# A change to a kernel

A Trainium2 kernel in raw Bass. Each change is traced through the code before it is run; then its result is given, and at the end why.

## The inputs

The reference program's inputs, by name, type and shape:

~~~text
L0_attn_x: float32 [1, 2048, 128]
L0_attn_Wqkv: float32 [128, 384]
L0_attn_bqkv: float32 [384]
L0_attn_Wout: float32 [128, 128]
L0_attn_bout: float32 [128]
L0_ffn_W_up: float32 [64, 1024]
L0_ffn_A_up: float32 [64, 64, 32]
L0_ffn_B_up: float32 [64, 64, 32]
L0_ffn_scale_up: float32 [1]
L0_ffn_bias_up: float32 [4096]
L0_ffn_W_down: float32 [64, 4096]
L0_ffn_A_down: float32 [64, 32, 64]
L0_ffn_B_down: float32 [64, 32, 64]
L0_ffn_scale_down: float32 [1]
L0_ffn_bias_down: float32 [1024]
L1_attn_W_in: float32 [512, 128]
L1_attn_conv_w: float32 [256, 1, 4]
L1_attn_conv_b: float32 [256]
L1_attn_W_B: float32 [64, 256]
L1_attn_W_C: float32 [256, 64]
L1_attn_D_param: float32 [256]
L1_attn_W_out: float32 [128, 256]
L1_attn_ln_gamma: float32 [128]
L1_attn_ln_beta: float32 [128]
L1_ffn_phi_w: float32 [2048, 128]
L1_ffn_phi_b: float32 [2048]
L1_ffn_expert_w: float32 [64, 128, 128]
L1_ffn_expert_b: float32 [64, 128]
~~~

## The kernel

This version passes the check below. Parts that the changes do not touch are left out, as marked.

~~~python
from contextlib import ExitStack
import numpy as np
import concourse.bass as bass
from concourse import mybir
F32 = mybir.dt.float32
BF16 = mybir.dt.bfloat16
I32 = mybir.dt.int32
U32 = mybir.dt.uint32
ALU = mybir.AluOpType
ACT = mybir.ActivationFunctionType
AX_X = mybir.AxisListType.X
P = 128
NEG = -1.0e30
EPS = 1e-5
class Count:
    def __init__(self, sem):
        self.sem, self.n = sem, 0
    def up(self, ins):
        ins.then_inc(self.sem, 1)
        self.n += 1
        return self.n
    def settle(self, eng):
        eng.wait_ge(self.sem, self.n)
# ... lines 24 to 26 left out
    def sb(self, name, shape, dt=F32):
        return self.ctx.enter_context(self.nc.sbuf_tensor(f"{self.tag}_{name}", shape, dt))
# ... lines 29 to 35 left out
class Norm:
# ... lines 37 to 48 left out
    def tile_stats(self, t, src):
        self.chain.up(self.nc.vector.bn_stats(self.stats[:, t, :], src))
    def variance(self, dve, t0=0, t1=None):
# ... lines 52 to 54 left out
        self.chain.settle(dve)
        me, mo, se, so = (st[:, t0:t1, k] for k in (1, 4, 2, 5))
        v.tensor_tensor(col(0), me, mo, ALU.add)
        v.tensor_tensor(col(1), me, mo, ALU.subtract)
        self.chain.up(v.tensor_tensor(col(3), se, so, ALU.add))
        self.chain.settle(dve)
        v.tensor_scalar(col(2), col(0), 0.5, None, ALU.mult)
        self.chain.up(v.scalar_tensor_tensor(out=col(4), in0=col(1), scalar=0.25, in1=col(1), op0=ALU.mult, op1=ALU.mult))
        self.chain.up(v.tensor_scalar(col(3), col(3), 1.0 / P, EPS, ALU.mult, ALU.add))
        self.chain.settle(dve)
        v.tensor_tensor(col(5), col(3), col(4), ALU.add).then_inc(self.var_ready, 1)
    def invert(self, dve, t0=0, t1=None, mark=0):
# ... lines 67 to 70 left out
        self.chain.up(v.reciprocal(col(6), col(7)))
        self.chain.settle(dve)
# ... lines 73 to 80 left out
    def scale(self, t, dst, src):
        return self.nc.vector.tensor_scalar(dst, src, self.tmp[:, 2, t:t + 1], self.tmp[:, 6, t:t + 1],
                                            ALU.subtract, ALU.mult)
def scale_on_dve(ln, dst, src):
    for t in ln.dve_tiles:
        ln.scale(t, dst(t), src(t)).then_inc(ln.by_dve, 1)
def scale_on_act(act, ln, dst, src):
    act.wait_ge(ln.factors, 1)
    for t in ln.act_tiles:
        ln.nc.scalar.activation(dst(t), src(t), ACT.Identity, bias=ln.tmp[:, 1, t:t + 1], scale=ln.tmp[:, 6, t:t + 1]).then_inc(ln.by_act, 1)
def tiles_scaled(eng, ln, n):
    eng.wait_ge(ln.by_dve, n // 2)
    eng.wait_ge(ln.by_act, n // 2)
def add_dve_tiles(dve, ln, x, y, done=None):
    for n, t in enumerate(ln.dve_tiles):
        dve.wait_ge(ln.by_dve, n + 1)
        ins = ln.nc.vector.tensor_tensor(x[:, t, :], x[:, t, :], y(t), ALU.add)
        if done is not None:
            ins.then_inc(done, 1)
def add_act_tiles(pool, ln, x, y, done=None):
    for n, t in enumerate(ln.act_tiles):
        pool.wait_ge(ln.by_act, n + 1)
        ins = ln.nc.gpsimd.tensor_tensor(x[:, t, :], x[:, t, :], y(t), ALU.add)
        if done is not None:
            ins.then_inc(done, 1)
def attention(nc, x, c, d):
    H, DH, T = 16, 8, 2048
    NT = T // P
# ... lines 109 to 114 stand in the diff
    CHUNKS = ((0, 512), (512, 1024), (1024, 1536), (1536, 2048))
    STACKS = ((0, 512), (512, 1024), (1024, 2048))
    GROUPS = ((0, 4), (4, 8), (8, NT))
    NCH = len(CHUNKS)
    scale = DH ** -0.5
    with ExitStack() as ctx:
        used = []
        a = Alloc(nc, ctx, "at", used)
        psum = a.ps("psum", [P, 8, 512])
        SN, ST, PV, MISC = 0, 3, 6, 7
        qs = a.sb("q_stack", [P, NP, NW * P], BF16)
        ks = a.sb("k_stack", [P, NP, (NT + 2) * P], BF16)
        v9 = a.sb("v_and_one", [P, NT + 2, H, DH + 1])
        a_t = a.sb("attn_t", [P, NW * P])
        wqkv = a.sb("wqkv", [P, 3 * P])
        bqk = a.sb("bqk", [P, 2])
        bv = a.sb("bv", [P, 1])
        wout = a.sb("wout", [P, P])
        bout = a.sb("bout", [1, P])
        bias = a.sb("bias_row", [1, P])
        one = a.sb("one_row", [1, P])
        xn = a.sb("xn", [P, NT, P])
        y = xn
        xt = a.sb("xt", [P, T])
        rest = a.sb("rest", [P, 2, 2, 512])
# ... lines 140 to 147 stand in the diff
        rec = a.sb("rec", [P, H])
        attn = a.sb("attn", [P, H, DH])
        o_sb = a.sb("values_t", [P, NG, P])
        ln, ln_y = Norm(nc, a, "ln_x", NT), Norm(nc, a, "ln_y", NT)
        x_loaded = [a.sem(f"x_loaded_{k}") for k in range(len(GROUPS))]
        ident_loaded, qk_loaded, out_loaded = a.sem("ident_loaded"), a.sem("qk_loaded"), a.sem("out_loaded")
        pads, ones_filled, flags_filled, rows_in, v9_filled = (a.sem(k) for k in ("pads", "ones_filled", "flags_filled", "rows_in", "v9_filled"))
        consts, pv_zeroed = a.sem("consts"), a.sem("pv_zeroed")
        tp_done, xt_ready, q_done, k_done, v_done, hi_ready, rest_ready, mid_ready, low_ready, v_ready = (a.sem(k) for k in (
            "tp_psum", "xt_ready", "q_psum", "k_psum", "v_psum", "hi_ready", "rest_ready", "mid_ready", "low_ready", "v_ready"))
        stacked = [a.sem(f"stacked_{k}") for k in range(len(STACKS))]
        bias_done, bias_ready = a.sem("bias_psum"), a.sem("bias_ready")
        sn_done, sn_free, nch, mt_done, mt_ready = (a.sem(k) for k in ("sn_psum", "sn_free", "neg_max_chain", "mt_psum", "mt_ready"))
        nm_in = [a.sem(f"nm_in_{k}") for k in range(2)]
        st_done, exp_done, sel_done, pv_done, o_ready, on_done, rec_ready, norm_done, at_done, at_ready, y_ready = (a.sem(k) for k in (
            "st_psum", "exp_done", "sel_done", "pv_psum", "values_sbuf", "values_psum", "rec_ready", "norm_done", "at_psum", "at_ready", "y_ready"))
        misc_bf = psum[0:3 * H, MISC, 0:64].bitcast(BF16)
        head = lambda m, i: (m % 2, 2 * (m // 2) + i)
        def nat_unit(w, m):
            s = w - 2
            return NU * w + m + max(0, s - 3) + (1 if s >= 3 and m >= 2 else 0)
        def proj_unit(t):
            return min(NU * (t + 5) + 2, NU * NW) + t
        proj_at = {proj_unit(t): t for t in range(NT)}
        def slot_free(pe, n):
            if n < 3:
# ... lines 174 to 176 left out
            else:
                pe.wait_ge(sn_free, n - 2 - sum(k <= n - 3 for k in proj_at))
        with nc.Block() as block:
            @block.sync
            def _(sp):
                rows = d["x"].rearrange("(t p) c -> p t c", p=P)
                sp.dma_start(x[:, 0:4, :], rows[:, 0:4, :]).then_inc(x_loaded[0], 16)
# ... lines 184 to 186 left out
                for k in (1, 2):
                    t0, t1 = GROUPS[k]
                    sp.dma_start(x[:, t0:t1, :], rows[:, t0:t1, :]).then_inc(x_loaded[k], 16)
# ... lines 190 to 195 left out
                for half in range(2):
                    p0 = 64 * half
                    sp.dma_start(ks[p0 + FLAG:p0 + FLAG + 1, :, :], flags[:, :].unsqueeze(1).broadcast_to([1, NP, (NT + 2) * P])).then_inc(rows_in, 16)
                    sp.dma_start(ks[p0 + PARTS:p0 + PARTS + 3, :, :], ones[:, :].unsqueeze(1).broadcast_to([3, NP, (NT + 2) * P])).then_inc(rows_in, 16)
                    sp.dma_start(qs[p0 + FLAG:p0 + FLAG + 1, :, :], ones[0:1, 0:NW * P].unsqueeze(1).broadcast_to([1, NP, NW * P])).then_inc(rows_in, 16)
                def stack(group, kind):
                    r0, r1 = STACKS[group]
                    sp.wait_ge({"h": hi_ready, "m": mid_ready, "l": low_ready}[kind], 2 * r1 // 512)
                    for which, (dst, terms, pad) in enumerate(((qs, TERMS_Q, 64), (ks, TERMS_K, P))):
                        for n, k in enumerate(terms):
                            if k == kind:
                                for half in range(2):
                                    p0 = 64 * half + DH * n
                                    sp.dma_start(dst[p0:p0 + DH, :, pad + r0:pad + r1], part[k][64 * half:64 * half + 64, which, r0:r1]).then_inc(stacked[group], 16)
                def maxima_in(w):
                    sp.wait_ge(mt_ready, w + 1)
                    for half in range(2):
                        p0 = 64 * half + PARTS
                        sp.dma_start(qs[p0:p0 + 3, :, w * P:w * P + P], m_t[24 * half:24 * half + 24, w % 2, :]).then_inc(nm_in[w % 2], 16)
                for kind in "hml":
                    stack(0, kind)
                stack(1, "h")
                maxima_in(0)
                stack(1, "m")
                stack(1, "l")
                maxima_in(1)
                for n, kind in enumerate("hml"):
                    stack(2, kind)
                    maxima_in(2 + n)
                for w in range(5, NW):
                    maxima_in(w)
            @block.gpsimd
            def _(g):
                nc.gpsimd.memset(flags[:, P:(NT + 1) * P], 0.0)
                nc.gpsimd.memset(flags[:, 0:P], NEG)
                nc.gpsimd.memset(flags[:, (NT + 1) * P:], NEG).then_inc(flags_filled, 1)
                nc.gpsimd.memset(qs[:, :, 0:64], 0.0)
                nc.gpsimd.memset(qs[:, :, NT * P + 64:], 0.0)
                nc.gpsimd.memset(ks[:, :, 0:P], 0.0)
                nc.gpsimd.memset(ks[:, :, (NT + 1) * P:], 0.0).then_inc(pads, 1)
                ch = Count(consts)
                nc.gpsimd.memset(one[:, :], 1.0)
                nc.gpsimd.memset(c["identb"][:, :], 0.0)
                ch.up(nc.gpsimd.memset(mask[:, :], 0.0))
# ... lines 240 to 248 stand in the diff
                        nc.gpsimd.affine_select(out=e[:, gr, :, 0, :], in_=e[:, gr, :, 0, :], compare_op=ALU.is_ge,
                                                fill=0.0, base=0, pattern=[[0, GH], [-1, P]], channel_multiplier=1)
                        nc.gpsimd.affine_select(out=e[:, gr, :, 1, :], in_=e[:, gr, :, 1, :], compare_op=ALU.is_ge,
                                                fill=0.0, base=0, pattern=[[0, GH], [1, P]], channel_multiplier=-1).then_inc(sel_done, 1)
                for n, t in enumerate((14, 15)):
                    g.wait_ge(ln_y.by_act, n + 1)
                    nc.gpsimd.tensor_tensor(x[:, t, :], x[:, t, :], y[:, t, :], ALU.add)
            @block.vector
            def _(dve):
                v = nc.vector
                v.memset(v9[:, :, :, :], 1.0).then_inc(v9_filled, 1)
                v.memset(ones[:, :], 1.0).then_inc(ones_filled, 1)
                def scale_x(t0, t1):
                    for t in range(t0, t1, 2):
                        ln.scale(t, xn[:, t, :], x[:, t, :]).then_inc(ln.by_dve, 1)
                def stats(k):
                    dve.wait_ge(x_loaded[k], 16)
                    for t in range(*GROUPS[k]):
                        ln.tile_stats(t, x[:, t, :])
                    ln.variance(dve, *GROUPS[k])
                def split(ch):
                    r0, r1 = CHUNKS[ch]
                    n = r1 - r0
                    for w in range(2):
                        src = psum[:, (2, 4)[w] + ch % 2, 0:n]
                        dve.wait_ge(hi_ready, 2 * ch + w + 1)
                        if ch >= 2:
                            dve.wait_ge(low_ready, 2 * ch + w - 3)
                        v.scalar_tensor_tensor(out=rest[:, ch % 2, w, 0:n], in0=src, scalar=bqk[:, w:w + 1], in1=part["h"][:, w, r0:r1],
                                               op0=ALU.add, op1=ALU.subtract).then_inc(rest_ready, 1)
                    for w in range(2):
                        dve.wait_ge(mid_ready, 2 * ch + w + 1)
                        v.tensor_tensor(part["l"][:, w, r0:r1], rest[:, ch % 2, w, 0:n], part["m"][:, w, r0:r1], ALU.subtract).then_inc(low_ready, 1)
                def maxima(w, m):
                    n = nat_unit(w, m)
# ... lines 284 to 297 stand in the diff
                    v.tensor_tensor(nm[:, :, 1, :], nm[:, :, 0, :], high(0), ALU.subtract).then_inc(nch, 1)
                    dve.wait_ge(nch, 2 * w + 1)
                    v.tensor_tensor(nm[:, :, 2, :], nm[:, :, 1, :], high(1), ALU.subtract).then_inc(nch, 1)
                def norm(w):
                    dve.wait_ge(on_done, w + 1)
                    if w >= 1:
                        dve.wait_ge(at_done, w)
                    nat = psum[:, MISC, :].rearrange("p (g r u m) -> p g r u m", g=NG, r=2, u=2)
                    rv = rec[:, :].rearrange("p (g u r) -> p g r u", g=NG, u=2)
                    av = attn[:, :, :].rearrange("p (g u r) d -> p g r u d", g=NG, u=2)
                    v.reciprocal(rv, nat[:, :, :, :, DH]).then_inc(rec_ready, 1)
                    dve.wait_ge(rec_ready, w + 1)
                    for r in range(2):
                        last = v.tensor_tensor(av[:, :, r], nat[:, :, r, :, 0:DH], rv[:, :, r].unsqueeze(3).broadcast_to([P, NG, 2, DH]), ALU.mult)
                    last.then_inc(norm_done, 1)
                def with_bias(t):
                    dve.wait_ge(y_ready, t + 1)
                    ln_y.tile_stats(t, y[:, t, :])
                def add_y(t):
                    ln_y.scale(t, y[:, t, :], y[:, t, :]).then_inc(ln_y.by_dve, 1)
                for k in range(3):
                    stats(k)
                    ln.invert(dve, *GROUPS[k], k)
                    scale_x(*GROUPS[k])
                    if k == 1:
                        split(0)
                for ch in range(1, NCH):
                    split(ch)
                dve.wait_ge(out_loaded, 48)
                dve.wait_ge(bias_done, 1)
# ... lines 328 to 334 stand in the diff
                        maxima(w, m)
                    parts(w)
                for s in range(NW):
                    for m in range(NU):
                        if s + 2 < NW:
                            maxima(s + 2, m)
                        if m == 1 and s >= 3:
                            with_bias(s - 3)
                        if m == 5 and s >= 1:
                            norm(s - 1)
                    if s + 2 < NW:
                        parts(s + 2)
                    if s == NW - 2:
                        ln_y.variance(dve, 0, 12)
                        ln_y.invert(dve, 0, 12, 0)
                        for t in range(0, 6):
                            add_y(t)
                    if s == NW - 1:
                        for t in range(6, 12):
                            add_y(t)
                        for t in range(0, 12):
                            dve.wait_ge(ln_y.by_dve, t + 1)
                            v.tensor_tensor(x[:, t, :], x[:, t, :], y[:, t, :], ALU.add)
                with_bias(NT - 2)
                norm(NW - 1)
# ... lines 360 to 363 left out
                for t in (12, 13):
                    dve.wait_ge(ln_y.by_dve, t + 1)
                    v.tensor_tensor(x[:, t, :], x[:, t, :], y[:, t, :], ALU.add)
            @block.scalar
            def _(act):
                def scale_x(k):
                    act.wait_ge(ln.factors, k + 1)
                    for t in range(GROUPS[k][0] + 1, GROUPS[k][1], 2):
                        nc.scalar.activation(xn[:, t, :], x[:, t, :], ACT.Identity, bias=ln.tmp[:, 1, t:t + 1], scale=ln.tmp[:, 6, t:t + 1]).then_inc(ln.by_act, 1)
# ... lines 373 to 376 left out
                def high(ch):
                    r0, r1 = CHUNKS[ch]
                    for w in range(2):
                        act.wait_ge((q_done, k_done)[w], ch + 1)
                        nc.scalar.activation(part["h"][:, w, r0:r1], psum[:, (2, 4)[w] + ch % 2, 0:r1 - r0], ACT.Identity, bias=bqk[:, w:w + 1], scale=1.0).then_inc(hi_ready, 1)
# ... lines 382 to 412 left out
                def exps(w, m):
                    n = NU * w + m
# ... lines 415 to 417 left out
                    nc.scalar.activation(e[:, m // 2, 2 * (m % 2):2 * (m % 2) + 2, :, :].rearrange("p h j q -> p (h j q)"), psum[:, ST + n % 3, :], ACT.Exp, scale=scale).then_inc(exp_done, 1)
# ... lines 419 to 431 left out
                def take_y(t):
                    n = proj_unit(t)
                    act.wait_ge(sn_done, n + 1)
                    nc.scalar.copy(y[:, t, :], psum[:, SN + n % 3, 0:P]).then_inc(y_ready, 1)
                take_maxima(0)
                take_maxima(1)
                for s in range(NW):
                    for m in range(NU):
# ... lines 440 to 456 left out
                for t in (14, 15):
                    nc.scalar.activation(y[:, t, :], y[:, t, :], ACT.Identity, bias=ln_y.tmp[:, 1, t:t + 1], scale=ln_y.tmp[:, 6, t:t + 1]).then_inc(ln_y.by_act, 1)
            @block.tensor
            def _(pe):
                def keep_warm(n):
                    for _ in range(n):
                        nc.tensor.matmul(psum[:, 5, :].rearrange("p (k n) -> p k n", k=4), c["identb"][:, :], c["identb"][:, :].unsqueeze(1).broadcast_to([P, 4, P]), start=True, stop=True)
                def transposes(ch):
                    r0, r1 = CHUNKS[ch]
                    tiles_scaled(pe, ln, r1 // P)
                    if ch >= 2:
                        pe.wait_ge(xt_ready, ch - 1)
                    for t in range(r0 // P, r1 // P):
                        last = nc.tensor.transpose(psum[:, ch % 2, P * t - r0:P * t - r0 + P], xn[:, t, :], c["ident"][:, :])
                    last.then_inc(tp_done, 1)
                def project_qk(ch):
                    r0, r1 = CHUNKS[ch]
                    pe.wait_ge(xt_ready, ch + 1)
                    for w in range(2):
                        if ch >= 2:
                            pe.wait_ge(rest_ready, 2 * ch + w - 3)
                        nc.tensor.matmul(psum[:, (2, 4)[w] + ch % 2, 0:r1 - r0], wqkv[:, w * P:w * P + P], xt[:, r0:r1], start=True, stop=True).then_inc((q_done, k_done)[w], 1)
                def project_v(ch):
                    r0, r1 = CHUNKS[ch]
                    if ch >= 2:
                        pe.wait_ge(v_ready, ch - 1)
                    for t in range(r0 // P, r1 // P):
                        last = nc.tensor.matmul(psum[:, 6 + ch % 2, P * t - r0:P * t - r0 + P], xt[:, P * t:P * t + P], wqkv[:, 2 * P:3 * P], start=True, stop=True)
                    last.then_inc(v_done, 1)
                def natural(w, m):
                    n = nat_unit(w, m)
                    if m == 0:
                        last_tile = min(w + 1, NT)
                        for ch, (r0, r1) in enumerate(STACKS):
# ... lines 491 to 500 stand in the diff
                    if m == 0:
                        pe.wait_ge(nm_in[w % 2], 32 * (w // 2 + 1))
                    if n >= 3:
                        pe.wait_ge(exp_done, n - 2)
                    for i in range(2):
                        r, j = head(m, i)
                        rows = slice(64 * r, 64 * r + PARTS + 3)
                        for b in range(2):
                            last = nc.tensor.matmul(psum[:, ST + n % 3, 256 * i + P * b:256 * i + P * b + P], ks[rows, j, (w + b) * P:(w + b) * P + P], qs[rows, j, w * P:w * P + P], start=True, stop=True)
                    last.then_inc(st_done, 1)
                def values(w, g):
                    if g == 0 and w >= 1:
                        pe.wait_ge(o_ready, w)
                    pe.wait_ge(sel_done, NG * w + g + 1)
                    for b in range(2):
                        for k in range(GH):
                            h = GH * g + 2 * (k % 2) + k // 2
                            last = nc.tensor.matmul(psum[32 * k:32 * k + DH + 1, PV, P * g:P * g + P], v9[:, w + b, h, :], e[:, g, k, b, :], start=(b == 0), stop=(b == 1))
                    last.then_inc(pv_done, 1)
                def maxima_t(w):
                    pe.wait_ge(nch, 2 * w + 2)
                    if w == 1:
                        pe.wait_ge(mt_ready, 1)
                    if w >= 3:
                        pe.wait_ge(at_ready, w - 2)
                    nc.tensor.transpose(misc_bf, nm[:, :, :, :].rearrange("p r k h -> p (r k h)").bitcast(BF16).rearrange("p (n b) -> p n b", b=2)[:, :, 1], c["identb"][:, :]).then_inc(mt_done, 1)
# ... lines 527 to 530 left out
                        last = nc.tensor.transpose(psum[:, MISC, P * g:P * g + P], o_sb[:, g, :], c["ident"][:, :])
                    last.then_inc(on_done, 1)
                def attn_t(w):
                    pe.wait_ge(norm_done, w + 1)
                    nc.tensor.transpose(psum[:, MISC, 0:P], attn[:, :, :].rearrange("p h d -> p (h d)"), c["ident"][:, :]).then_inc(at_done, 1)
                def project(t):
                    n = proj_unit(t)
                    slot_free(pe, n)
                    pe.wait_ge(at_ready, t + 2)
                    col = 64 + P * t
                    nc.tensor.matmul(psum[:, SN + n % 3, 0:P], one[:, :], bias[:, :], start=True, stop=False)
                    nc.tensor.matmul(psum[:, SN + n % 3, 0:P], a_t[:, col:col + P], wout[:, :], start=False, stop=True).then_inc(sn_done, 1)
                pe.wait_ge(ident_loaded, 16)
                transposes(0)
                pe.wait_ge(qk_loaded, 32)
                project_qk(0)
                transposes(1)
                project_v(0)
                project_qk(1)
                for ch in range(2, NCH):
                    transposes(ch)
                    project_v(ch - 1)
                    project_qk(ch)
                project_v(NCH - 1)
                pe.wait_ge(out_loaded, 48)
                pe.wait_ge(v_ready, NCH)
# ... lines 557 to 563 stand in the diff
                pe.wait_ge(bias_ready, 1)
                pe.wait_ge(pv_zeroed, 1)
                for w in range(2):
                    for m in range(NU):
                        natural(w, m)
                    maxima_t(w)
                for s in range(NW):
                    for m in range(NU):
                        transposed(s, m)
                        if s + 2 < NW:
                            natural(s + 2, m)
                        if m == 0 and s >= 1:
                            values(s - 1, 2)
                        if m == 1 and s >= 1 and s + 1 < NW:
                            maxima_t(s + 1)
                        if m == 1 and s >= 3:
                            project(s - 3)
                        if m == 2 and s >= 1:
                            values(s - 1, 3)
                        if m == 4 and s >= 1:
                            values_nat(s - 1)
                        if m == 4:
                            values(s, 0)
                        if m == 6 and s >= 1:
                            attn_t(s - 1)
                        if m == 6:
# ... lines 590 to 598 left out
def kmoe(nc, x, c, d):
    T, R, E, D1, F1, K = 256, 8, 64, 32, 64, 2
# ... lines 601 to 603 left out
    with ExitStack() as ctx:
        a = Alloc(nc, ctx, "ff")
        psum = a.ps("psum", [P, 8, W])
# ... lines 607 to 667 left out
        with nc.Block() as block:
            @block.sync
            def _(sp):
                sp.dma_start(wup[:, :, :], d["w_up"]).then_inc(up_loaded, 16)
                sp.dma_start(ids[:, :], d["expert_ids"].broadcast_to([P, E])).then_inc(up_loaded, 16)
# ... lines 673 to 676 left out
                sp.dma_start(scales[:, 0:1], d["scale_up"].broadcast_to([P, 1])).then_inc(small_loaded, 16)
                sp.dma_start(scales[:, 1:2], d["scale_down"].broadcast_to([P, 1])).then_inc(small_loaded, 16)
# ... lines 679 to 686 left out
            def _(g):
                nc.gpsimd.memset(zeros[:, :], 0.0).then_inc(zero_ready, 1)
                nc.gpsimd.memset(x4[:, 0:G // 2, :], 0.0).then_inc(x4_zero, 1)
                for gr in range(3):
                    g.wait_ge(ln_y.by_act, 4 * gr + 4)
                    nc.gpsimd.tensor_tensor(x[:, 4 * gr:4 * gr + 4, :], x[:, 4 * gr:4 * gr + 4, :], y_rows[:, 4 * gr:4 * gr + 4, :], ALU.add)
            @block.vector
            def _(dve):
                v = nc.vector
                def scale_x(t0, t1):
                    for t in range(t0, t1, 2):
                        ln.scale(t, xn[:, t, :], x[:, t, :]).then_inc(ln.by_dve, 1)
                def route(n, src, at):
                    rch.up(v.tensor_copy(lg[:, :, :], src))
                    rch.settle(dve)
                    for t in range(2):
                        rch.up(v.max(mx[:, t, :], lg[:, t, :]))
                    rch.settle(dve)
                    v.tensor_tensor(dv[:, :], mx[:, :, 1], mx[:, :, 0], ALU.subtract).then_inc(gap_ready, 1)
                    for t in range(2):
                        rch.up(v.max_index(ix[:, t, :], mx[:, t, :], lg[:, t, :]))
                    rch.settle(dve)
                    rch.up(v.tensor_copy(ef[:, :, :], ix[:, :, 0:K]))
                    rch.settle(dve)
# ... lines 711 to 715 left out
                    rch.up(v.tensor_scalar(dv[:, :], ev[:, :], 1.0, None, ALU.add))
                    rch.settle(dve)
                    rch.up(v.reciprocal(pr[:, 0, :], dv[:, :]))
                    rch.settle(dve)
                    rch.up(v.tensor_tensor(pr[:, 1, :], ev[:, :], pr[:, 0, :], ALU.mult))
                    rch.settle(dve)
# ... lines 722 to 736 left out
                v.tensor_tensor(halves[:, :], c["ident"][:, 0:E], c["ident"][:, E:2 * E], ALU.add).then_inc(halves_ready, 1)
# ... lines 738 to 749 left out
                for j in range(NB):
                    for r in range(4):
                        dve.wait_ge(h_done, 2 * j + r // 2 + 1)
                        v.scalar_tensor_tensor(out=h[:, :, 32 * j + r:32 * j + 32:4].rearrange("p o g -> p g o"), in0=psum[:, h_bank(4 * j + r), :].rearrange("p (g o) -> p g o", o=F1),
                                               scalar=scales[:, 0:1], in1=bias_up[:, :].unsqueeze(1).broadcast_to([P, 8, F1]),
                                               op0=ALU.mult, op1=ALU.add).then_inc(hb_ready, 1)
# ... lines 756 to 764 left out
                def take_y(gr):
# ... lines 766 to 768 left out
                    for w in range(2):
                        v.scalar_tensor_tensor(out=yb[:, gr % 2, :, w, :], in0=psum[:, w, 0:8 * D1].rearrange("p (n a) -> p n a", n=8), scalar=scales[:, 1:2],
                                               in1=bias_dn[:, :].unsqueeze(1).broadcast_to([P, 8, D1]), op0=ALU.mult, op1=ALU.add).then_inc(y_ready, 1)
# ... lines 772 to 782 left out
                for t in range(12, NT):
                    dve.wait_ge(ln_y.by_act, t + 1)
                    v.tensor_tensor(x[:, t, :], x[:, t, :], y_rows[:, t, :], ALU.add)
            @block.scalar
            def _(act):
                s = nc.scalar
                def scale_x(t0, t1, mark):
                    act.wait_ge(ln.factors, mark + 1)
                    for t in range(t0 + 1, t1, 2):
                        s.activation(xn[:, t, :], x[:, t, :], ACT.Identity, bias=ln.tmp[:, 1, t:t + 1], scale=ln.tmp[:, 6, t:t + 1]).then_inc(ln.by_act, 1)
# ... lines 793 to 797 left out
                for k in range(4):
                    s.copy(x4[:, G // 2 + 8 * k:G // 2 + 8 * k + 8, :], zeros[:, :].unsqueeze(1).broadcast_to([P, 8, P])).then_inc(x4_zero, 1)
# ... lines 800 to 809 left out
                rows = xt.rearrange("p (g b r) -> p b g r", b=4, r=R)
                def blocks(q):
                    for b in range(4):
                        s.copy(x4[32 * b:32 * b + 32, :, 32 * b + 8 * q:32 * b + 8 * q + 8], rows[32 * q:32 * q + 32, b]).then_inc(x4_part, 1)
# ... lines 814 to 859 left out
                def norm_y(gr):
                    act.wait_ge(ln_y.factors, gr + 1)
                    for t in range(4 * gr, 4 * gr + 4):
                        s.activation(y_rows[:, t, :], psum[:, nat_bank(gr), P * (t % 4):P * (t % 4) + P], ACT.Identity,
                                     bias=ln_y.tmp[:, 1, t:t + 1], scale=ln_y.tmp[:, 6, t:t + 1]).then_inc(ln_y.by_act, 1)
# ... lines 865 to 874 left out
            def _(pe):
# ... lines 876 to 884 left out
                rows = xt.rearrange("p (n t r) -> p t r n", t=2, r=R)
                for t in range(2):
                    for r in range(R):
                        last = t_.matmul(psum[:, 4, E * t:E * t + E], rows[:, t, r], wup[:, r, :], start=(r == 0), stop=(r == R - 1))
# ... lines 889 to 919 left out
                def second(j, pair, part):
# ... lines 921 to 925 left out
                    for g2 in range(4 * part, 4 * part + 4):
                        for k in range(K):
                            for s in range(2):
                                for r in (2 * pair, 2 * pair + 1):
                                    rows = slice(32 * r, 32 * r + 32)
                                    last = t_.matmul(psum[64 * s:64 * s + 64, h_bank(4 * j + r), F1 * g2:F1 * g2 + F1], z[rows, j % 2, 2 * g2 + s, k, :],
                                                     ga_up[rows, 16 * j + 2 * g2 + s, k, :], start=(k == 0), stop=(k == K - 1))
# ... lines 933 to 947 left out
                for o in range(F1):
                    for s in range(2):
                        rows, col = slice(64 * s, 64 * s + 64), 64 * (o % 2)
                        last = t_.matmul(psum[col:col + 64, s, 0:N], wdn[rows, o, :], h[rows, o, :], start=(o < 2), stop=(o >= F1 - 2))
# ... lines 952 to 959 left out
                def take_down(u):
# ... lines 961 to 963 left out
                    for cc in range(4):
                        for m in range(2):
                            for k in range(K):
                                rows = slice(64 * k, 64 * k + 64)
                                if u < ND:
                                    sel = oht[rows, 0, m, :]
                                    factor = bdn[rows, 4 * u + cc, :]
                                else:
                                    sel = oht[rows, 1, :, m::2]
                                    factor = adn[rows, 4 * (u - ND) + cc, :]
# ... lines 974 to 982 left out
                def first_down(ch):
                    if ch >= 2:
                        pe.wait_ge(v_ready, 2 * ch - 2)
                    for n2 in range(8):
                        for w in range(2):
                            for s in range(2):
                                rows, n = slice(64 * s, 64 * s + 64), 16 * ch + 2 * n2 + w
                                last = t_.matmul(psum[64 * w:64 * w + 64, v_bank(ch) + s, 64 * n2:64 * n2 + 64], h[rows, :, n],
                                                 gb_dn[rows, n, :, :].rearrange("p k b -> p (k b)"), start=True, stop=True)
                    last.then_inc(v_done, 1)
                def second_down(ch):
# ... lines 994 to 996 left out
                    for nn in range(4):
                        for s in range(2):
                            idx = 4 * (nn // 2) + 2 * s + nn % 2
                            for k in range(K):
                                for tl in range(2):
                                    for w in range(2):
                                        rows, col, n2 = slice(64 * w, 64 * w + 64), 32 * (2 * (ch % 2) + tl), 4 * tl + nn
                                        last = t_.matmul(psum[col:col + 32, w, D1 * idx:D1 * idx + D1], vs[rows, ch % 4, s, n2, k, :],
                                                         ga_dn[rows, 64 * s + 8 * ch + n2, k, :], start=(k == 0), stop=(k == K - 1))
# ... lines 1006 to 1026 left out
def ssm(nc, x, c, d, s):
    T, NT, NC, W = 2048, 16, 4, 512
    NB, S, K = 2, 64, 4
    with ExitStack() as ctx:
        a = Alloc(nc, ctx, "sm")
        psum = s["psum"]
# ... lines 1033 to 1060 left out
        loads = [(w_in[:, :], d["w_in"]), (cw[:, :, :], d["conv_w"]), (cb[:, :], d["conv_b"]), (wb[:, :, :], d["w_b"]), (wc[:, :], d["w_c"]),
                 (dp[:, :], d["d_param"]), (wo[:, :, :], d["w_out"]), (gamma[:, :], d["gamma"].broadcast_to([P, P])), (beta[:, :], d["beta"].broadcast_to([P, P]))]
        with nc.Block() as block:
            @block.sync
            def _(sp):
# ... lines 1066 to 1068 left out
                sp.dma_start(s["phi_b"][:, :], d["phi_b"].broadcast_to([P, 2048])).then_inc(s["phi_loaded"], 16)
                sp.dma_start(s["expert_w"][:, :, :], d["expert_w"]).then_inc(s["experts_loaded"], 16)
                for k in range(4):
                    sp.dma_start(s["expert_b"][32 * k:32 * k + 32, :, :], d["expert_b"].rearrange("(j n) h -> n j h", n=4)[k:k + 1].broadcast_to([32, 16, P]))\
# ... lines 1073 to 1127 left out
            def _(act):
# ... lines 1129 to 1133 left out
                def take_x(ch):
                    for b in range(NB):
                        act.wait_ge(in_done, 2 * NB * ch + b + 1)
                        nc.scalar.copy(xin[:, b, K - 1 + W * ch:K - 1 + W * ch + W], psum[:, b, :])
                        nc.scalar.activation(u[:, b, W * ch:W * ch + W], psum[:, b, :], ACT.Identity, bias=cb[:, b:b + 1], scale=cw[:, b, K - 1:K]).then_inc(xin_ready, 1)
# ... lines 1139 to 1168 left out
            def _(g):
                nc.gpsimd.memset(s["one"][:, :], 1.0)
                nc.gpsimd.tensor_scalar(centre[:, :], c["ident"][:, :], -1.0 / P, None, ALU.add).then_inc(centre_ready, 1)
                ch = Count(sel_chain)
                g.wait_ge(s["phi_loaded"], 32)
                ch.up(nc.gpsimd.tensor_scalar(s["phi_b"][:, :], s["phi_b"][:, :], 1.0 / P, None, ALU.mult))
                nc.gpsimd.memset(s["same_slot"][:, :], 0.0)
                nc.gpsimd.memset(s["from_group"][:, :, :], 0.0)
                ch.up(nc.gpsimd.memset(s["sel_slot"][:, :], 0.0))
                slots = s["sel_slot"][:, :].rearrange("q (n p) -> q n p", n=4)
                for k in range(3):
                    ch.settle(g)
                    ch.up(nc.gpsimd.affine_select(out=slots, in_=slots, compare_op=ALU.not_equal, fill=1.0, base=-32 * k, pattern=[[0, 4], [-1, 32]],
                                                  channel_multiplier=1))
                for k in range(-3, 4):
                    ch.settle(g)
                    ch.up(nc.gpsimd.affine_select(out=s["same_slot"][:, :], in_=s["same_slot"][:, :], compare_op=ALU.not_equal,
                                                  fill=1.0, base=32 * k, pattern=[[-1, P]], channel_multiplier=1))
                ch.settle(g)
                groups = s["from_group"][:, :, :].rearrange("q g (n p) -> q g n p", n=4)
                ch.up(nc.gpsimd.affine_select(out=groups, in_=groups, compare_op=ALU.not_equal, fill=1.0, base=0, pattern=[[-32, 4], [0, 4], [-1, 32]],
                                              channel_multiplier=1))
# ... lines 1191 to 1196 left out
                for k in range(4):
                    g.wait_ge(phi_part, k + 1)
                    part = s["phi_centred"][:, W * k:W * k + W]
                    nc.gpsimd.tensor_tensor(part, part, s["phi_b"][:, W * k:W * k + W], ALU.add).then_inc(phi_biased, 1)
                add_act_tiles(g, ln_o, x, lambda t: z[:, t, :])
            @block.vector
            def _(dve):
# ... lines 1204 to 1212 left out
                def convolve(ch):
                    dve.wait_ge(xin_ready, NB * (ch + 1))
                    tap_at = [0] * NB
                    for k in range(K - 2, -1, -1):
                        for b in range(NB):
# ... lines 1218 to 1221 left out
                            ins = v.scalar_tensor_tensor(out=acc, in0=tap, scalar=cw[:, b, k:k + 1], in1=acc, op0=ALU.mult, op1=ALU.add)
                            if k == 0:
                                ins.then_inc(conv_done, 1)
                            else:
                                tap_at[b] = cch.up(ins)
                def recur(ch):
# ... lines 1228 to 1231 left out
                    v.tensor_tensor_scan(hs[:, W * ch:W * ch + W], decay[:, :], bu[:, W * ch:W * ch + W], start, ALU.mult, ALU.add).then_inc(hs_ready, 1)
                def skip(ch):
                    for b in range(NB):
                        dve.wait_ge(y_done, NB * ch + b + 1)
                        v.scalar_tensor_tensor(out=yg[:, b, W * ch:W * ch + W], in0=u[:, b, W * ch:W * ch + W], scalar=dp[:, b:b + 1], in1=psum[:, 5 + b, :],
                                               op0=ALU.mult, op1=ALU.add).then_inc(yd_ready, 1)
                def residual(ch):
# ... lines 1239 to 1241 left out
                    v.tensor_tensor(z[:, 4 * ch:4 * ch + 4, :], psum[:, 7, :].rearrange("p (t n) -> p t n", t=4), xn[:, 4 * ch:4 * ch + 4, :], ALU.add).then_inc(z_ready, 1)
# ... lines 1243 to 1257 left out
                for t in range(NT):
                    och.up(v.scalar_tensor_tensor(out=z[:, t, :], in0=z[:, t, :], scalar=ln_z.tmp[:, 2, t:t + 1], in1=gamma[:, :], op0=ALU.subtract, op1=ALU.mult))
                base = och.n
                for t in range(NT):
                    dve.wait_ge(och.sem, base - NT + t + 1)
                    och.up(v.scalar_tensor_tensor(out=z[:, t, :], in0=z[:, t, :], scalar=ln_z.tmp[:, 6, t:t + 1], in1=beta[:, :], op0=ALU.mult, op1=ALU.add))
                for t in range(NT):
                    dve.wait_ge(och.sem, base + t + 1)
# ... lines 1266 to 1269 left out
def soft_moe(nc, x, c, d, s, out):
# ... lines 1271 to 1278 left out
    with ExitStack() as ctx:
        a = Alloc(nc, ctx, "mo")
        psum = s["psum"]
# ... lines 1282 to 1316 left out
        to_cells = lambda t: t.rearrange("p (h l) -> p h l", l=NL).unsqueeze(2).broadcast_to([P, NE // 2 // NL, NS, NL])
# ... lines 1318 to 1320 left out
        with nc.Block() as block:
            @block.sync
            def _(sp):
                rows = out.rearrange("(t p) c -> p t c", p=P)
                def store(t0, t1):
                    sp.dma_start(rows[:, t0:t1, :], x[:, t0:t1, :]).then_inc(stored, 16)
# ... lines 1327 to 1335 left out
            def _(g):
# ... lines 1337 to 1351 left out
                def residual(ch, t0, t1):
                    g.wait_ge(ln_o.by_dve, 4 * ch + 4)
                    nc.gpsimd.tensor_tensor(x[:, t0:t1, :], x[:, t0:t1, :], y[:, t0:t1, :], ALU.add).then_inc(o_ready, 1)
                for n in range(NC):
# ... lines 1356 to 1366 left out
                    nc.gpsimd.tensor_tensor(tot[:, ch % 2, :], first, ec[:, ch % 2, j, :], ALU.add).then_inc(added, 1)
# ... lines 1368 to 1372 left out
            def _(pe):
# ... lines 1374 to 1395 left out
                def maxima_t(half):
# ... lines 1397 to 1402 left out
                    for t in range(8):
                        last = nc.tensor.transpose(bank[:, P * t:P * t + P], nm3[:, 8 * half + t, :], c["identb"][:, :])
# ... lines 1405 to 1523 left out
            def _(act):
                def scale_x(tiles, group):
                    act.wait_ge(ln.factors, group + 1)
                    for t in tiles:
                        nc.scalar.activation(xn[:, t, :], x[:, t, :], ACT.Identity, bias=ln.tmp[:, 1, t:t + 1], scale=ln.tmp[:, 6, t:t + 1]).then_inc(ln.by_act, 1)
                def take_x(q):
                    act.wait_ge(tp_done, q + 1)
                    nc.scalar.activation(xt[:, W * q:W * q + W], psum[:, 4 + q, :], ACT.Identity, bias=s["one"][:, 0:1], scale=1.0).then_inc(xt_ready, 1)
# ... lines 1532 to 1580 left out
                for t in range(NT):
                    nc.scalar.activation(xh[:, t, :], slot_tile(t), ACT.Tanh, bias=ln_s.tmp[:, 1, t:t + 1], scale=ln_s.tmp[:, 6, t:t + 1]).then_inc(tanh_done, 1)
# ... lines 1583 to 1594 left out
            def _(dve):
                v = nc.vector
                def scale_x(tiles):
                    for t in tiles:
                        ln.scale(t, xn[:, t, :], x[:, t, :]).then_inc(ln.by_dve, 1)
                def expert_max(u):
# ... lines 1601 to 1603 left out
                    v.tensor_reduce(mn[:, u % 4, :].rearrange("p (h l) -> p h l", l=NL), per_expert(lc[:, u % 4, :]), AX_X, ALU.max).then_inc(maxed, 1)
                def slot_max(u):
                    v.tensor_reduce(part_max[:, u % 2, u // 2, :], per_slot(lc[:, u % 4, :]), mybir.AxisListType.XY, ALU.max, negate=True).then_inc(slot_maxed, 1)
                def sums(u):
                    dve.wait_ge(exp_done, u + 1)
                    v.tensor_reduce(sm[:, u % 4, :].rearrange("p (h l) -> p h l", l=NL), per_expert(ls[:, u % 4, :]), AX_X, ALU.add).then_inc(summed, 1)
# ... lines 1610 to 1613 left out
                def neg_max(half):
                    t = slice(8 * half, 8 * half + 8)
                    dve.wait_ge(slot_maxed, U // 2 * (half + 1))
                    nch.up(v.tensor_tensor(nmax[:, t, :], part_max[:, 0, t, :], part_max[:, 1, t, :], ALU.min))
                    for k in range(2):
                        nch.settle(dve)
                        nch.up(v.tensor_copy(nm3[:, t, NS * k:NS * k + NS], nmax[:, t, :]))
                        nch.settle(dve)
                        nch.up(v.tensor_tensor(nmax[:, t, :], nmax[:, t, :], nm3[:, t, NS * k:NS * k + NS], ALU.subtract))
                    nch.settle(dve)
# ... lines 1624 to 1630 left out
                def slot_values(q):
                    dve.wait_ge(ys_done, q + 1)
                    v.tensor_tensor(yt[:, 4 * q:4 * q + 4, :], psum[:, 4 + q, :].rearrange("p (j h) -> p j h", j=4), eb[:, 4 * q:4 * q + 4, :], ALU.add)\
# ... lines 1634 to 1639 left out
                def scale(ch, j):
# ... lines 1641 to 1644 left out
                def finish(ch):
# ... lines 1646 to 1649 left out
                    for t in range(4 * ch, 4 * ch + 4):
                        ln_o.scale(t, y[:, t, :], out_tile(t)).then_inc(ln_o.by_dve, 1)
# ... lines 1652 to 1688 left out
                for ch in range(NCH):
                    invert_total(ch)
                    for j in range(NJ):
                        scale(ch, j)
# ... lines 1693 to 1696 left out
                v.tensor_tensor(x[:, 12:14, :], x[:, 12:14, :], y[:, 12:14, :], ALU.add).then_inc(o_last, 1)
def sandwich(nc, args, out):
    with ExitStack() as ctx:
        a = Alloc(nc, ctx, "all")
        x = a.sb("x", [P, 16, P])
        consts = dict(ident=a.sb("ident", [P, P]), identb=a.sb("ident_bf16", [P, P], BF16))
        attention(nc, x, consts, args)
        kmoe(nc, x, consts, args)
        slots = dict(psum=a.ps("psum", [P, 8, 512]), phi=a.sb("phi", [P, 2048]), phi_b=a.sb("phi_b", [P, 2048]), phi_centred=a.sb("phi_centred", [P, 2048]),
                     expert_w=a.sb("expert_w", [P, 64, P]), expert_b=a.sb("expert_b", [P, 16, P]), one=a.sb("one", [P, 1]),
                     sel_slot=a.sb("sel_slot", [96, P], BF16), same_slot=a.sb("same_slot", [P, P]), from_group=a.sb("from_group", [P, 4, P]),
                     phi_loaded=a.sem("phi_loaded"), experts_loaded=a.sem("experts_loaded"), phi_ready=a.sem("phi_ready"))
        ssm(nc, x, consts, args, slots)
        soft_moe(nc, x, consts, args, slots, out)
# ... lines 1711 to 1760 left out
~~~

## The check

Each version is built for the chip and then run in the instruction-level simulator with its race detector on. The run must end, and the outputs must be finite and agree with the reference within bounds. A version can fail by a data race, a semaphore race, a deadlock, NaN or inf, wrong values, a read of memory that it has not written, or a refusal by the build. The simulator fills memory that was never written with NaN and refuses most reads of bytes that still belong to an earlier tile.

## Change 1, to the kernel above

~~~diff
--- before.py
+++ after.py
@@ -109,6 +109,7 @@
     NG, GH, NP = 4, 4, 8
     NW = NT + 1
     NU = 8
+    QC, WIN = 32, 160
     FLAG, PARTS = 48, 49
     WARM = 24
     TERMS_Q, TERMS_K = "hhhmml", "hmlhmh"
@@ -140,8 +141,7 @@
         part = {k: a.sb(f"part_{k}", [P, 2, T], BF16) for k in "hml"}
         ones = a.sb("ones", [3, (NT + 2) * P], BF16)
         flags = a.sb("flags", [1, (NT + 2) * P], BF16)
-        mask = a.sb("mask", [P, 2 * P], BF16)
-        masked = a.sb("masked", [P, 6, 2 * P], BF16)
+        mask = a.sb("mask", [P, WIN], BF16)
         nm = a.sb("neg_max", [P, 2, 3, NP])
         m_t = a.sb("neg_max_t", [3 * H, 2, P], BF16)
         e = a.sb("exp", [P, NG, GH, 2, P])
@@ -240,9 +240,12 @@
                 ch.settle(g)
                 ch.up(nc.gpsimd.affine_select(out=c["identb"][:, :], in_=c["identb"][:, :], compare_op=ALU.not_equal,
                                               fill=1.0, base=0, pattern=[[-1, P]], channel_multiplier=1))
-                ch.up(nc.gpsimd.affine_select(out=mask[:, :], in_=mask[:, :], compare_op=ALU.is_ge, fill=NEG, base=0, pattern=[[1, 2 * P]], channel_multiplier=-1))
                 ch.settle(g)
-                ch.up(nc.gpsimd.affine_select(out=mask[:, :], in_=mask[:, :], compare_op=ALU.is_ge, fill=NEG, base=P, pattern=[[-1, 2 * P]], channel_multiplier=1))
+                for p0 in range(0, P, QC):
+                    ch.up(nc.gpsimd.affine_select(out=mask[p0:p0 + QC, :], in_=mask[p0:p0 + QC, :], compare_op=ALU.is_ge, fill=NEG, base=0, pattern=[[1, WIN]], channel_multiplier=-1))
+                ch.settle(g)
+                for p0 in range(0, P, QC):
+                    ch.up(nc.gpsimd.affine_select(out=mask[p0:p0 + QC, :], in_=mask[p0:p0 + QC, :], compare_op=ALU.is_ge, fill=NEG, base=P, pattern=[[-1, WIN]], channel_multiplier=1))
                 for w in range(NW):
                     for gr in range(NG):
                         g.wait_ge(exp_done, NU * w + 2 * gr + 2)
@@ -284,14 +287,8 @@
                     if m == 0 and w >= 1:
                         dve.wait_ge(mt_done, w)
                     dve.wait_ge(sn_done, n + 1)
-                    k = NU * w + m
-                    if k >= 3:
-                        dve.wait_ge(sn_free, k - 2)
-                    for i in range(2):
-                        r, j = head(m, i)
-                        last = v.tensor_tensor_reduce(out=masked[:, 2 * (k % 3) + i, :], in0=psum[:, SN + n % 3, 256 * i:256 * i + 256], in1=mask[:, :], scale=-1.0, scalar=3.0e38,
-                                                      op0=ALU.add, op1=ALU.min, accum_out=nm[:, r, 0, j:j + 1])
-                    last.then_inc(sn_free, 1)
+                    r, j = head(m, 0)
+                    v.tensor_reduce(nm[:, r, 0, j:j + 2], psum[:, SN + n % 3, 0:2 * WIN].rearrange("p (i k) -> p i k", i=2), AX_X, ALU.max, negate=True).then_inc(sn_free, 1)
                 def parts(w):
                     dve.wait_ge(sn_free, NU * w + NU)
                     high = lambda k: nm[:, :, k, :].bitcast(BF16).rearrange("p r (h b) -> p r h b", b=2)[:, :, :, 1]
@@ -328,7 +325,7 @@
                 v.tensor_tensor(bias[:, :], bout[:, :], psum[0:1, 7, 0:P], ALU.add).then_inc(bias_ready, 1)
                 dve.wait_ge(v_ready, NCH)
                 v.memset(psum[:, PV, :], 0.0).then_inc(pv_zeroed, 1)
-                dve.wait_ge(consts, 4)
+                dve.wait_ge(consts, 10)
                 dve.wait_ge(bias_ready, 1)
                 for w in range(2):
                     for m in range(NU):
@@ -491,10 +488,13 @@
                             if r0 < last_tile * P <= r1:
                                 pe.wait_ge(stacked[ch], 16 * 24)
                     slot_free(pe, n)
+                    nc.tensor.matmul(psum[:, SN + n % 3, 0:2 * WIN].rearrange("p (i k) -> p i k", i=2), c["identb"][:, :], mask[:, :].unsqueeze(1).broadcast_to([P, 2, WIN]), start=True, stop=False)
                     for i in range(2):
                         r, j = head(m, i)
                         rows = slice(64 * r, 64 * r + PARTS)
-                        last = nc.tensor.matmul(psum[:, SN + n % 3, 256 * i:256 * i + 256], qs[rows, j, w * P:w * P + P], ks[rows, j, w * P:w * P + 2 * P], start=True, stop=True)
+                        for q in range(0, P, QC):
+                            k0 = w * P + q
+                            last = nc.tensor.matmul(psum[q:q + QC, SN + n % 3, WIN * i:WIN * i + WIN], qs[rows, j, k0:k0 + QC], ks[rows, j, k0:k0 + WIN], start=False, stop=(i == 1))
                     last.then_inc(sn_done, 1)
                 def transposed(w, m):
                     n = NU * w + m
@@ -557,7 +557,7 @@
                 nc.tensor.matmul(psum[0:1, 7, 0:P], bv[:, 0:1], wout[:, :], start=True, stop=True).then_inc(bias_done, 1)
                 pe.wait_ge(xt_ready, NCH)
                 pe.wait_ge(rest_ready, 2 * NCH)
-                pe.wait_ge(consts, 4)
+                pe.wait_ge(consts, 10)
                 keep_warm(WARM)
                 pe.wait_ge(pads, 1)
                 pe.wait_ge(rows_in, 96)
~~~

### Trace

1. The diff, in order.
   - Names `QC, WIN = 32, 160`.
   - `mask` shrinks to [128, 160] bf16 and `masked` goes.
   - The two whole-tile selects on `mask` become four 32-partition selects each, all counted on `consts`.
   - `maxima` drops its self-wait on `sn_free` and two `tensor_tensor_reduce` for one `tensor_reduce` over 320 PSUM columns into `nm`.
   - The DVE wait on `consts` goes from 4 to 10.
   - `natural` gains an identity-times-mask matmul with `start=True`, then eight 32-row matmuls with `start=False`, in bank `SN + n % 3`.
   - The PE wait on `consts` goes from 4 to 10.
   - SBUF use falls, so no sum is needed.

2. Count on `consts`. The mask memset brings `ch.n` to 1 and the identity select to 2. The first loop over `p0` = 0, 32, 64, 96 gives 6, the second gives 10. Both waits say 10, which is the final value, so mask and `identb` are complete when they pass. Between the loops `ch.settle(g)` waits for 6. That matters, because the second loop reads what the first wrote. Before the first loop a settle at 2 covers the memset at 1. Does any printed wait still use 4? No; both were changed.

3. Mask contents. The first loop's selects take `mask[p0:p0 + QC, :]` with `base=0` and multiplier -1, the second's with `base=P` and multiplier 1. With the channel counted from the operand's first partition, row r of each block keeps k >= r, then k <= r + 128. At r = 0 the columns kept are 0..128; at r = 31 they are 31..159, which just fits in WIN = 160. All four blocks are alike. Would a channel counted from partition 0 of the memory break this? Yes: block 96 would then keep k >= 96 + r. The Trainium skill does not say which origin `affine_select` uses. Splitting with an unchanged base only makes sense with a relative count, the usual meaning of a channel in an instruction that starts at a partition. A small doubt remains.

4. Window against keys. The old rule for query p of window w was key column k in [p, p+128] from `w * P`. Now p = q + r, and the key slice begins at `k0 = w * P + q`, so local column c is old column q + c. Kept c in [r, r+128] is old [q+r, q+r+128], the same set.
   - w = 0, q = 0: keys 0..159.
   - w = 8, q = 64: `k0` = 1088, keys 1088..1247, queries 1088..1119.
   - w = 16, q = 96: `k0` = 2144, keys end at 2304 = (NT + 2) * P, queries end at 2176 = NW * P.

   All in bounds. The union of keys for a window is `w*P .. w*P+256`, as before, so the `stacked`, `pads` and `rows_in` waits still cover every byte read.

5. The mask matmul. Output is [128, 2, 160] in one bank, 320 fp32 = 1280 bytes of 2048. Stationary is `identb` [128, 128] bf16; moving is `mask` broadcast to [128, 2, 160], also bf16. N = 320 is within 512. The identity transposed times the mask gives mask row m in output row m, once for each i. NEG and 0 are finite, so no NaN arises from 0 times NEG.

6. Accumulation. Would a `start=False` matmul overwrite the mask? The Trainium skill on PSUM says a first matmul clears the bits over the bank and the quadrants it writes, then sets them on what it writes. The mask matmul writes all four quadrants and columns 0..319. The later ones write rows q..q+31, one quadrant each, columns `160*i .. 160*i+159`; every bit there is set, so they add. No later matmul of the unit has `start=True`, so nothing clears the bits. The next unit in that bank starts afresh with its own `start=True`, and `project` also starts with `start=True`.

7. The closing flag: `stop=(i == 1)` leaves i = 0 without a stop. Is columns 0..159 read in an open group? Each quadrant gets a stopping matmul at i = 1 in the same bank, and the group was opened over the whole region by one start. On the chip `last_mm` has no effect. A checker that tracks groups per bank and quadrant finds all closed at the last one; one that tracked them per column would object, which no printed line settles.

8. PE tile legality and collisions. Stationary is [49, 32] at partition 0 or 64, output at 0, 32, 64 or 96. That is a 64-row by 32-column tile; `second_down` already uses 64 rows with a 32-partition output. Could different row tiles hit one bank at once? `r = m % 2` is fixed within a unit, so all eight matmuls share one row tile, and different column tiles may share a bank. The mask matmul uses all 128 rows, overlapping the row groups of what follows. Adjacent units, which switch r, use different banks of the three. Units three apart share a bank and may switch r too; there `slot_free` makes PE wait for the earlier unit's reader, which had waited for `sn_done`, so the hazard closes.

9. Completion. Only the last matmul, i = 1 and q = 96, carries `then_inc(sn_done, 1)`. The Trainium skill on TensorE states that matmuls start and complete in program order, so one increment on the last one covers all nine. `sn_done` still rises once per unit, and `wait_ge(sn_done, n + 1)` stays matched.

10. Slot reuse. The mask matmul stands after `slot_free(pe, n)`, so the bank is not written while DVE reads it. The wait's value is built from one `sn_free` increment per maxima unit; the new single `tensor_reduce` still gives one, on the instruction that does the reading. At n = 3, with no projection yet, it needs 1: the reader of unit 0. Part of `slot_free` is left out, but the diff does not touch it.

11. The reduce. Input [128, 2, 160], axis X, max with negate: output [128, 2]. `head(m, 0)` is (m % 2, 2*(m//2)) and `head(m, 1)` has j + 1, so `j:j + 2` takes both heads. For m = 7: r = 1, j = 6, columns 6..7 of NP = 8. The old value was min of -(s + mask), equal to -max(s + mask). One PSUM input and an fp32 SBUF output are legal for VectorE, and `slot_max` uses `negate=True` with the same operation.

12. The removed self-wait `dve.wait_ge(sn_free, k - 2)` guarded only the three slots of `masked`, which no longer exists. For `nm`, m = 0 still waits on `mt_done` w, and `parts` still waits on `sn_free` NU*w + NU, so it reads after all eight reduces. Units write disjoint columns of `nm`. This closes.

13. Deadlock? PE waits on `consts` 10, which Pool reaches before its loop on `exp_done`. No Pool wait was added that depends on PE. Nothing new can form a cycle.

14. Weighing. No fault was found. The riskiest new access is the `start=False` accumulation of 32-row matmuls onto the mask, closed by the mask matmul's `start=True` over `psum[:, SN + n % 3, 0:2 * WIN]`. The residual doubts are the channel origin of the partition-offset selects and the stop flag for i = 0. The forecast is a pass.

Verdict before the run: it passes the check (chance of passing: 86 in 100).

### Result

The version passed the check. It also gave the right result on a Trainium2 chip.

## Why change 1 passed

A near version failed with a data race:

~~~text
RaceCondition: Serialization hazard (Pool instruction with Q7 core 2 reading SBUF partitions 32-47 then Pool instruction with Q7 core 0 reading SBUF partitions 32-47): the earlier instruction is Pool instruction #16 and engine Pool is only synchronized with Pool instructions through #14 when the current instruction issues; two Q7 cores both reading, or both writing, the same 16 SBUF partitions at the same time can corrupt data and hang the Pool engine (seen on trn2 hardware). Make the Pool engine wait for the earlier instruction's completion before it issues the current one.
Earlier instruction:
[cut]
~~~

From that version to this one:

~~~diff
--- before.py
+++ after.py
@@ -241,4 +241,5 @@
                 ch.up(nc.gpsimd.affine_select(out=c["identb"][:, :], in_=c["identb"][:, :], compare_op=ALU.not_equal,
                                               fill=1.0, base=0, pattern=[[-1, P]], channel_multiplier=1))
+                ch.settle(g)
                 for p0 in range(0, P, QC):
                     ch.up(nc.gpsimd.affine_select(out=mask[p0:p0 + QC, :], in_=mask[p0:p0 + QC, :], compare_op=ALU.is_ge, fill=NEG, base=0, pattern=[[1, WIN]], channel_multiplier=-1))
@@ -488,4 +489,5 @@
                                 pe.wait_ge(stacked[ch], 16 * 24)
                     slot_free(pe, n)
+                    nc.tensor.matmul(psum[:, SN + n % 3, 0:2 * WIN].rearrange("p (i k) -> p i k", i=2), c["identb"][:, :], mask[:, :].unsqueeze(1).broadcast_to([P, 2, WIN]), start=True, stop=False)
                     for i in range(2):
                         r, j = head(m, i)
@@ -493,7 +495,6 @@
                         for q in range(0, P, QC):
                             k0 = w * P + q
-                            last = nc.tensor.matmul(psum[q:q + QC, SN + n % 3, WIN * i:WIN * i + WIN], qs[rows, j, k0:k0 + QC], ks[rows, j, k0:k0 + WIN], start=True, stop=False)
-                    edges = lambda t, h: t.rearrange("p (h a b) -> p h a b", h=h, b=QC)[:, :, 0:5:4, :]
-                    nc.tensor.matmul(edges(psum[:, SN + n % 3, 0:2 * WIN], 2), c["identb"][:, :], edges(mask[:, :], 1).broadcast_to([P, 2, 2, QC]), start=False, stop=True).then_inc(sn_done, 1)
+                            last = nc.tensor.matmul(psum[q:q + QC, SN + n % 3, WIN * i:WIN * i + WIN], qs[rows, j, k0:k0 + QC], ks[rows, j, k0:k0 + WIN], start=False, stop=(i == 1))
+                    last.then_inc(sn_done, 1)
                 def transposed(w, m):
                     n = NU * w + m
~~~

The place most easily broken is the switch on Pool from whole-tile selects to 32-partition selects. The `identb` select starts at partition 0, so core 2 handles partitions 32-47. The select on `mask[32:64]` starts at partition 32 and counts its cores from there, so core 0 handles 32-47. The two buffers differ, but two cores would read the same 16 partitions.

The rule, from the message, is that the Pool engine must wait for the earlier instruction's completion. The GPSIMD page agrees that consecutive Pool instructions are no barrier between cores.

The `ch.settle(g)` before the first `for p0` loop supplies it. `consts` is 1 after the mask memset and 2 after the `identb` select, so the settle waits for 2. The near version lacks that line, and its message names core 2 then core 0 on partitions 32-47, both reading. The pair is the `identb` select and the `p0 = 32` select: the Pool instructions before the `identb` select are memsets, which read nothing, and the `p0 = 0` select does not reach partitions 32-47.

Inside a loop the four blocks are disjoint. The second loop repeats the first one's core map, behind a settle at 6. The later whole-tile selects on `e` wait for `exp_done`, which lies behind the PE wait `consts` 10.

On PE, the mask matmul's `start=True` opens the bank and the `start=False` matmuls add to it.

The trace in hindsight. The forecast was right. Step 2 came nearest: it counted the settle before the first loop at 2, but gave as its reason that it "covers the memset at 1". That is true, yet the settle before the `identb` select already covered the memset; the need is for the `identb` select at 2, and no step looked at which Q7 cores share partitions. Steps 4 to 6 recount correctly and decided the PE side.



Step 3 rested on a guess about the channel origin; the right result in simulator and chip fits a count from the operand's start. Step 7's doubt about the missing stop for i = 0 is settled for this checker. Step 10 leaned on `slot_free`, partly left out.

To carry over. When a whole-partition Pool instruction is followed by Pool instructions on slices that start at other partitions, map cores from each start partition and check for a completion wait between them, even when the buffers differ.
